# A change to a kernel

A Trainium2 kernel in Tile. Each change is traced through the code before it is run; then its result is given, and at the end why.

## The inputs

The reference program's inputs, by name, type and shape:

~~~text
x: float32 [64, 64, 128]
ctx_1024: float32 [64, 64, 128]
mask_BxSx1_ff1: float32 [64, 64, 1]
mask_BxSx1024_bf0: bool [64, 64, 128]
mask_Bx1xSxS2_if1: int32 [64, 1, 64, 64]
mask_Bx1xSxS2_ik0: int32 [64, 1, 64, 64]
L0_xattn_content_bias: float32 [16, 64]
L0_xattn_position_bias: float32 [16, 64]
L0_xattn_Wq: float32 [128, 1024]
L0_xattn_Wk: float32 [128, 1024]
L0_xattn_Wv: float32 [128, 1024]
L0_xattn_Wr: float32 [128, 1024]
L0_xattn_Wo: float32 [1024, 128]
L0_xattn_ln1_g: float32 [128]
L0_xattn_ln1_b: float32 [128]
L0_xattn_W1: float32 [128, 512]
L0_xattn_b1: float32 [512]
L0_xattn_W2: float32 [512, 128]
L0_xattn_b2: float32 [128]
L0_xattn_ln2_g: float32 [128]
L0_xattn_ln2_b: float32 [128]
L1_xattn_msa_Wv: float32 [8, 8]
L1_xattn_msa_Wk: float32 [8, 8]
L1_xattn_msa_Wq: float32 [8, 8]
L1_xattn_msa_Wo: float32 [128, 128]
L1_xattn_msa_bo: float32 [128]
L1_xattn_ca_Wv: float32 [8, 8]
L1_xattn_ca_Wk: float32 [8, 8]
L1_xattn_ca_Wq: float32 [8, 8]
L1_xattn_ca_Wo: float32 [128, 128]
L1_xattn_ca_bo: float32 [128]
L1_xattn_ff_W1: float32 [512, 128]
L1_xattn_ff_b1: float32 [512]
L1_xattn_ff_W2: float32 [128, 512]
L1_xattn_ff_b2: float32 [128]
L1_xattn_ln1_g: float32 [128]
L1_xattn_ln1_b: float32 [128]
L1_xattn_ln2_g: float32 [128]
L1_xattn_ln2_b: float32 [128]
L1_xattn_ln3_g: float32 [128]
L1_xattn_ln3_b: float32 [128]
L2_xattn_Wt: float32 [128, 128]
L2_xattn_bt: float32 [128]
L2_xattn_Wv: float32 [128, 128]
L2_xattn_bv: float32 [128]
L2_xattn_Wg: float32 [128, 256]
L2_xattn_bg: float32 [128]
L2_xattn_gamma: float32 [128]
L2_xattn_beta: float32 [128]
L3_xattn_sa_ln_g: float32 [128]
L3_xattn_sa_ln_b: float32 [128]
L3_xattn_sa_in_w: float32 [384, 128]
L3_xattn_sa_in_b: float32 [384]
L3_xattn_sa_out_w: float32 [128, 128]
L3_xattn_sa_out_b: float32 [128]
L3_xattn_ca_q_ln_g: float32 [128]
L3_xattn_ca_q_ln_b: float32 [128]
L3_xattn_ca_kv_ln_g: float32 [128]
L3_xattn_ca_kv_ln_b: float32 [128]
L3_xattn_ca_in_w: float32 [384, 128]
L3_xattn_ca_in_b: float32 [384]
L3_xattn_ca_out_w: float32 [128, 128]
L3_xattn_ca_out_b: float32 [128]
L3_xattn_moe_ln_g: float32 [128]
L3_xattn_moe_ln_b: float32 [128]
L3_xattn_router_w: float32 [8, 128]
L3_xattn_router_b: float32 [8]
L3_xattn_e_fc1_w: float32 [8, 512, 128]
L3_xattn_e_fc1_b: float32 [8, 512]
L3_xattn_e_fc2_w: float32 [8, 128, 512]
L3_xattn_e_fc2_b: float32 [8, 128]
~~~

## The kernel

This version passes the check below. Parts that the changes do not touch are left out, as marked.

~~~python
from contextlib import ExitStack
import concourse.bass as bass
import concourse.tile as tile
from concourse import mybir
from concourse.masks import make_identity
from concourse._compat import with_exitstack
F32 = mybir.dt.float32
I32 = mybir.dt.int32
U8 = mybir.dt.uint8
AF = mybir.ActivationFunctionType
ALU = mybir.AluOpType
AX = mybir.AxisListType
P = 128
B = 64
S = 64
D = 128
NB = 8
T = NB * S
NBLK = T // P
NG = B // NB
NP = 8
NE = 8
NFC = 4
NEG = -1.0e30
EPS = 1e-5
_C = {}
_n = 0
for _name, _w in [
    ("cb", 8), ("pb", 8), ("l0_b1", 4), ("npm", 32), ("l1_b1", 4), ("bt", 1), ("bv", 1),
    ("sa_g", 1), ("sa_b", 1), ("cq_g", 1), ("cq_b", 1), ("ckv_g", 1), ("ckv_b", 1),
    ("moe_g", 1), ("moe_b", 1), ("sa_in_b", 3), ("ca_in_b", 3), ("fc1_b", 32),
]:
    _C[_name] = (_n, _n + _w)
    _n += _w
NCOL = _n
_ROWS = [
# ... lines 37 to 41 left out
_R = {name: i * P for i, name in enumerate(_ROWS)}
_RB = len(_ROWS) * P
NROW = _RB + NE
@with_exitstack
def kernel_body(ctx: ExitStack, tc: tile.TileContext, a: dict, out: bass.AP):
    nc = tc.nc
    const = ctx.enter_context(tc.tile_pool(name="const", bufs=1))
    dram = ctx.enter_context(tc.tile_pool(name="dram", bufs=5, space=bass.MemoryType.DRAM))
    pools = {}
    def ctile(shape, name, dtype=F32):
        return const.tile(shape, dtype, tag=name, name=name)
    def wtile(shape, tag, bufs, dtype=F32):
        return pools["work"].tile(shape, dtype, tag=tag, bufs=bufs, name=tag)
    def pmm(name="mm"):
        return pools["psm"].tile([P, 512], F32, tag="mm", name=name)
    class stage:
        def __init__(self, name, **psum):
            self.name, self.psum = name, psum
        def __enter__(self):
            self.stack = ExitStack()
            enter = self.stack.enter_context
            pools["work"] = enter(tc.tile_pool(name=f"{self.name}_work", bufs=2))
            for k, n in self.psum.items():
                pools[k] = enter(tc.tile_pool(name=f"{self.name}_{k}", bufs=n, space=bass.MemoryType.PSUM))
        def __exit__(self, *e):
            self.stack.close()
    def v3(ap, n):
        return ap.rearrange("p (a b) -> p a b", a=n)
    def last(ap, n):
        return ap.unsqueeze(2).to_broadcast([ap.shape[0], ap.shape[1], n])
    def mid(ap, n):
        return ap.unsqueeze(1).to_broadcast([ap.shape[0], n, ap.shape[1]])
    def drive(work):
        running, wait, at = [], 0, 0
        while at < len(work) or running:
            if at < len(work) and wait <= 0:
                start, wait = work[at]
                running.append(start())
                at += 1
            wait -= 1
            for gen in list(running):
                if next(gen, "end") == "end":
                    running.remove(gen)
    cols = ctile([P, NCOL], "cols")
    nc.sync.dma_start(cols, a["cols"])
    def col(name, i=0):
        at = _C[name][0] + i
        return cols[:, at : at + 1]
    rows = ctile([P, NROW], "rows")
    def row(name, n=P):
        at = _R[name] if name != "rb" else _RB
        return rows[:, at : at + n]
    ident = ctile([P, P], "ident")
    make_identity(nc, ident[:, :])
    nhalf = ctile([P, NBLK], "nhalf")
    nc.gpsimd.memset(nhalf, -0.5)
    xs = [ctile([P, T], f"x{g}") for g in range(NG)]
    def transpose4(src):
        pt = pmm("tr4")
        for k in range(NBLK):
            nc.tensor.transpose(pt[:, k * P : (k + 1) * P], src[:, k * P : (k + 1) * P], ident)
        return pt
    def turned(src, tag="T", bufs=5):
        pt = transpose4(src)
        t = wtile([P, T], tag, bufs)
        nc.scalar.copy(t, pt)
        return t
    def normalise(dst, src, npm=None):
        st = wtile([P, NBLK, 6], "st6", 4)
        mv = wtile([P, NBLK, 2], "mv", 4)
        rs = wtile([P, NBLK], "rs", 4)
        for k in range(NBLK):
            nc.vector.bn_stats(st[:, k, :], src[:, k * P : (k + 1) * P])
        for k in range(NBLK):
            nc.vector.bn_aggr(mv[:, k, :], st[:, k, :])
        nc.vector.tensor_scalar(
            rs, mv[:, :, 1:2].rearrange("p a b -> p (a b)"), EPS, None, ALU.add
        )
        nc.gpsimd.tensor_tensor(rs, rs, nhalf, ALU.pow)
        if npm is not None:
            nc.gpsimd.tensor_tensor(rs, rs, npm, ALU.mult)
        if npm is None:
            nm = wtile([P, NBLK], "nmr", 4)
            nc.vector.scalar_tensor_tensor(
                nm, mv[:, :, 0:1].rearrange("p a b -> p (a b)"), -1.0, rs, op0=ALU.mult, op1=ALU.mult
            )
        yield
        for k in range(NBLK):
            ks = slice(k * P, (k + 1) * P)
            if npm is None:
                nc.scalar.activation(
                    dst[:, ks], src[:, ks], AF.Identity, scale=rs[:, k : k + 1], bias=nm[:, k : k + 1]
                )
            else:
                nc.vector.tensor_scalar(
                    dst[:, ks], src[:, ks], mv[:, k, 0:1], rs[:, k : k + 1], ALU.subtract, ALU.mult
                )
    def affine(dst, src, g, b, npm=None):
        nc.gpsimd.tensor_tensor(v3(dst[:, :], NBLK), v3(src[:, :], NBLK), mid(row(g), NBLK), ALU.mult)
        if npm is None:
            nc.gpsimd.tensor_tensor(v3(dst[:, :], NBLK), v3(dst[:, :], NBLK), mid(row(b), NBLK), ALU.add)
        else:
            for k in range(NBLK):
                nc.vector.scalar_tensor_tensor(
                    dst[:, k * P : (k + 1) * P], row(b), npm[:, k : k + 1],
                    dst[:, k * P : (k + 1) * P], op0=ALU.mult, op1=ALU.add,
                )
    def add_row(t, r):
        r = row(r) if isinstance(r, str) else r
        nc.gpsimd.tensor_tensor(v3(t[:, :], NBLK), v3(t[:, :], NBLK), mid(r, NBLK), ALU.add)
    def project(srcT, w):
        ps = pmm("proj")
        nc.tensor.matmul(ps if srcT.ndim == 2 else v3(ps[:, :], NB), lhsT=w, rhs=srcT, start=True, stop=True)
        return ps
    def tokens_by(srcT, w, n=1):
        ps = pmm("tok")
        for k in range(NBLK):
            for c in range(n):
                nc.tensor.matmul(
                    ps[:, k * P : (k + 1) * P],
                    lhsT=srcT(c)[:, k * P : (k + 1) * P],
                    rhs=w(c),
                    start=(c == 0),
                    stop=(c == n - 1),
                )
        return ps
    def hidden(srcT, w1, b1, hs, cs):
        for c in cs:
            ps = project(srcT, w1[:, c * P : (c + 1) * P])
            h = wtile([P, T], "h1", 6)
            if c % 2:
                nc.scalar.activation(h, ps, AF.Relu, bias=col(b1, c))
            else:
                nc.vector.tensor_scalar(h, ps, col(b1, c), 0.0, ALU.add, ALU.max)
            hs.append(h)
    def first_layer():
        wq0 = wtile([P, 1024], "wq0", 1)
        wk0 = wtile([P, 1024], "wk0", 1)
        wv0 = wtile([P, 1024], "wv0", 1)
        wo0 = wtile([P, NP, D], "wo0", 1)
        rT = wtile([P, NP, P], "rT", 1)
        w1_0 = wtile([P, 512], "w1_0", 1)
        w2_0 = wtile([P, NFC, D], "w2_0", 1)
        wr0 = [wtile([P, 512], "h1", 6) for _ in range(2)]
        peT = wtile([P, P], "peT", 1)
        pb8 = wtile([P, NP], "pb8", 1)
        cb8 = wtile([P, NP], "cb8", 1)
        nc.sync.dma_start(wq0, a["wq0"])
        nc.scalar.dma_start(peT, a["peT"])
        for h in range(2):
            nc.scalar.dma_start(wr0[h], a["wr0"][:, h * 512 : (h + 1) * 512])
        pb, cb = (cols[:, _C[k][0] : _C[k][1]] for k in ("pb", "cb"))
        nc.vector.tensor_scalar(pb8, pb, 0.125, None, ALU.mult)
        nc.vector.tensor_scalar(cb8, cb, 0.125, None, ALU.mult)
        groups = {}
        def load(g):
            kv = wtile([P, NB, 2, S], "kv", 3)
            for j, name in ((1, "xT"), (0, "ctxT")):
                nc.sync.dma_start(
                    kv[:, :, j, :],
                    a[name][:, g * T : (g + 1) * T].rearrange("d (b i) -> d b i", i=S),
                )
            m8 = wtile([P, NBLK, P], "m8", 1, U8)
            maskb = wtile([P, NBLK, P], "mb0", 2)
            nc.sync.dma_start(
                m8, a["mask0"][g * NB : (g + 1) * NB].rearrange("(k b) q j -> (b q) k j", b=2)
            )
            nc.vector.tensor_scalar(maskb, m8, NEG, None, ALU.mult)
            groups[g] = {"kv": kv, "maskb": maskb}
# ... lines 211 to 223 left out
        def rel(p, q):
# ... lines 225 to 246 left out
            scr = dram.tile([8, P * (P + 1)], F32, tag="scr", name="scr")
# ... lines 248 to 260 left out
        def keys(p, kv):
            kT = wtile([P, NB, P], "kT0", 3)
            for hb in range(2):
                hs = slice(4 * hb, 4 * hb + 4)
                psk = pmm("psk")
                nc.tensor.matmul(
                    psk, lhsT=wk0[:, p * P : (p + 1) * P],
                    rhs=kv[:, hs, :, :].rearrange("p b c i -> p (b c i)"),
                    start=True, stop=True,
                )
                nc.scalar.copy(kT[:, hs, :], v3(psk[:, :], 4))
            return kT
# ... lines 273 to 305 left out
                nm = wtile([P, NBLK], "nm", 6)
# ... lines 307 to 318 left out
        def weights_turned(ss):
            pTs = []
            for r in range(2):
                pt = pmm("pt0")
                for k in range(NBLK):
                    nc.tensor.transpose(pt[:, k * P : (k + 1) * P], ss[r][:, k, :], ident)
                pT = wtile([P, T], "pT", 4)
                nc.vector.tensor_copy(pT, pt)
                pTs.append(pT)
            return pTs
        def products(pTs, v):
            av = pmm("av0")
            for b in range(NB):
                for r in range(2):
                    rp = slice(64 * r, 64 * r + 64)
                    nc.tensor.matmul(
                        av[rp, b * S : (b + 1) * S],
                        lhsT=v[:, b, rp],
                        rhs=pTs[r][:, b * S : (b + 1) * S],
                        start=True,
                        stop=True,
                    )
            cx = wtile([P, T], "cx", 2)
            nc.vector.tensor_copy(cx, av)
            return cx
# ... lines 344 to 364 left out
        held = {}
        ends = []
        REL, KEY, SOFT, VAL = 5, 3, 2, 1
        for t in range(-REL, n):
# ... lines 369 to 388 left out
            if live:
                g, p = divmod(t, NP)
                if p == 0:
                    acc = pools["psa"].tile([P, T], F32, tag="acc", name="acc")
# ... lines 393 to 409 left out
    def other_layers():
# ... lines 411 to 419 left out
        fc2b = wtile([NE, D], "fc2b", 1)
# ... lines 421 to 445 left out
        for i, name in enumerate(("sa_in_b", "ca_in_b")):
            nc.vector.tensor_scalar(bkm[:, i, :], m4, col(name, 1), None, ALU.mult)
        obias = wtile([P, 2, D], "obias", 1)
        bvb = wtile([P, 2, P], "bvb", 1)
        for i, name in enumerate(("sa_in_b", "ca_in_b")):
            nc.vector.tensor_copy(bvb[:, i, :], col(name, 2).to_broadcast([P, P]))
            pob = pmm("pob")
            nc.tensor.matmul(pob[:, 0:D], lhsT=bvb[:, i, :], rhs=wo3[:, i, :], start=True, stop=True)
            nc.vector.tensor_tensor(
                obias[:, i, :], pob[:, 0:D], row(("sa_ob", "ca_ob")[i]), ALU.add
            )
        desc = wtile([P, NE], "desc", 1)
        for e in range(NE):
            nc.gpsimd.memset(desc[:, e : e + 1], float(NE - e))
        vbs = [wtile([P, NB, 8, 18], f"vb{i}", 1) for i in range(3)]
        turn = [0]
        for vb in vbs:
            nc.gpsimd.memset(vb, 0.0)
            nc.gpsimd.memset(vb[0:64, :, :, 8:9], 1.0)
            nc.gpsimd.memset(vb[64:128, :, :, 17:18], 1.0)
        cts = {}
        def ctx_of(g, phase):
            key = (g, phase)
            if key not in cts:
                ct = wtile([P, NB, S], "ctx", 4)
                nc.sync.dma_start(
                    ct, a["ctxT"][:, g * T : (g + 1) * T].rearrange("d (b i) -> d b i", i=S)
                )
                cts[key] = ct
            return cts[key]
        def load_mask(g, name):
            mi = wtile([P, NBLK, S], "mi", 2, I32)
            nc.sync.dma_start(
                mi, a[name][g * NB : (g + 1) * NB].rearrange("(r t) o q k -> (t q) (r o) k", t=2)
            )
            mb = wtile([P, NBLK, S], "mb", 3)
            nc.vector.tensor_scalar(mb, mi, 0.0, NEG, ALU.is_equal, ALU.mult)
            return mb
        def small_heads(qT, kvT, wq, wk, wv, wo, scale, bias=None, maskb=None):
            psk = project(kvT, wk)
# ... lines 486 to 505 left out
            vb = None
            def scores(hb):
                sc = [pmm("sc") for _ in range(4)]
                for pl in range(2):
# ... lines 510 to 540 left out
            def values():
# ... lines 542 to 555 left out
                for jj in range(2):
                    pp = slice(64 * jj, 64 * jj + 64)
                    dst = vb[pp, :, :, 9 * jj : 9 * jj + 8]
                    src = psv[pp, :].rearrange("p (b h e) -> p b h e", b=NB, e=8)
                    nc.scalar.copy(dst, src)
                return vb
            def turn_weights(u):
                for gl in range(2):
                    n = 2 * u + gl
                    s = ss.pop(n)
                    pt = pmm("pt")
                    for i in range(4):
                        nc.tensor.transpose(
                            pt[:, i * P : (i + 1) * P],
                            s[:, 2 * i : 2 * i + 2, :].rearrange("p j k -> p (j k)"),
                            ident,
                        )
                    pT = wtile([P, 512], "pT", 8)
                    nc.scalar.activation(pT, pt, AF.Exp, scale=scale)
                    pTs[n] = pT
            def products(hb):
                av = pmm("av")
                for pl in range(2):
                    for g in range(4):
                        for s2 in range(2):
                            at = pl * 144 + (2 * g + s2) * 18
                            for b2 in range(2):
                                src = (2 * pl + s2) * P + b2 * S
                                nc.tensor.matmul(
                                    av[64 * b2 : 64 * b2 + 64, at : at + 18],
                                    lhsT=pTs[4 * hb + g][:, src : src + S],
                                    rhs=vb[:, 4 * hb + 2 * pl + b2, 2 * g + s2, :],
                                    start=True,
                                    stop=True,
                                )
                av4 = av[:, 0:288].rearrange("p (k c) -> p k c", c=9)
                rec = wtile([P, 32], "rec", 4)
                nc.vector.reciprocal(rec, av4[:, :, 8:9].rearrange("p k c -> p (k c)"))
                nc.vector.tensor_tensor(
                    o[:, hb * 256 : (hb + 1) * 256].rearrange("p (k c) -> p k c", c=8),
                    av4[:, :, 0:8],
                    last(rec[:, :], 8),
                    ALU.mult,
                )
# ... lines 600 to 618 left out
            yield tokens_by(lambda c: oT, lambda c: wo)
        def residual_ln(x, ps, g, b):
            z = wtile([P, T], "z", 3)
            nc.vector.tensor_tensor(z, ps, x, ALU.add)
            yield from normalise(z, z)
            affine(x, z, g, b)
        def attention(*args, **kw):
            ps = None
            for ps in small_heads(*args, **kw):
                if ps is None:
                    yield
            return ps
        sc1 = 1.0 / float(D) ** 0.5
        sc3 = 1.0 / float(8) ** 0.5
        def self1(g):
            x = xs[g]
            mb = load_mask(g, "mask_tgt")
            xT = turned(x)
            add_row(x, "msa_bo")
            yield
            ps = yield from attention(
                xT[:, :], v3(xT[:, :], NB), bd[:, 2, :], bd[:, 1, :], bd[:, 0, :], wo1[:, 0, :], sc1, maskb=mb
            )
            yield from residual_ln(x, ps, "l1_g1", "l1_be1")
        def cross1(g):
            x = xs[g]
            mb = load_mask(g, "mask_src")
            ct = ctx_of(g, 1)
            yT = turned(x)
            add_row(x, "ca_bo")
            yield
            ps = yield from attention(
                yT[:, :], ct, bd[:, 5, :], bd[:, 4, :], bd[:, 3, :], wo1[:, 1, :], sc1, maskb=mb
            )
            yield from residual_ln(x, ps, "l1_g2", "l1_be2")
        def forward1(g):
            x = xs[g]
            yT = turned(x)
            add_row(x, "ff_b2")
            yield
            hs = []
            hidden(yT, ff1, "l1_b1", hs, range(2))
            yield
            hidden(yT, ff1, "l1_b1", hs, range(2, 4))
            yield
            ps = tokens_by(lambda c: hs[c], lambda c: ff2[:, c, :], NFC)
            yield from residual_ln(x, ps, "l1_g3", "l1_be3")
        def layer2(g):
# ... lines 667 to 670 left out
            pool = wtile([P, NB], "pool", 2)
            nc.vector.tensor_reduce(pool, ct, axis=AX.X, op=ALU.add)
            nc.vector.tensor_scalar(pool, pool, 1.0 / S, None, ALU.mult)
            yield
            pv = pmm("pv")
            nc.tensor.matmul(pv[0:NB, 0:D], lhsT=pool, rhs=wv, start=True, stop=True)
            vp = wtile([NB, D], "vp", 3)
            nc.vector.tensor_tensor(vp, pv[0:NB, 0:D], row("l2_bv")[0:NB, :], ALU.add)
            pv2 = pmm("pv2")
            nc.tensor.matmul(pv2[:, 0:NB], lhsT=wv, rhs=pool, start=True, stop=True)
            vpT = wtile([P, NB], "vpT", 2)
            nc.vector.tensor_scalar(vpT, pv2[:, 0:NB], col("bv"), None, ALU.add)
            ptp = project(xT, wt)
            tpT = wtile([P, T], "T", 5)
            nc.scalar.activation(tpT, ptp, AF.Identity, bias=col("bt"))
            yield
            pa = pmm("pa")
            nc.tensor.matmul(pa[0:NB, :], lhsT=vpT, rhs=tpT, start=True, stop=True)
            eye = last(ident[0:NB, 0:NB], S)
            rwd = wtile([NB, NB, S], "rwd", 2)
            nc.vector.tensor_tensor(rwd, v3(pa[0:NB, :], NB), eye, ALU.mult)
            ag = wtile([NB, S], "ag", 2)
            nc.vector.tensor_reduce(ag, rwd.rearrange("p b l -> p l b"), axis=AX.X, op=ALU.add)
            yield
            am = wtile([NB, 2], "am", 2)
            nc.vector.tensor_reduce(am[:, 0:1], ag, axis=AX.X, op=ALU.max)
            nc.vector.tensor_scalar(ag, ag, am[:, 0:1], None, ALU.subtract)
            nc.scalar.activation(ag, ag, AF.Exp, scale=2.0, accum_out=am[:, 1:2])
            yield
            nc.vector.reciprocal(am[:, 1:2], am[:, 1:2])
            nc.vector.tensor_scalar(ag, ag, am[:, 1:2], None, ALU.mult)
            nc.vector.tensor_tensor(rwd, mid(ag[:, :], NB), eye, ALU.mult)
            rw2 = rwd.rearrange("p b l -> p (b l)")
            yield
            pw = pmm("pw")
            nc.tensor.matmul(pw, lhsT=vp, rhs=rw2, start=True, stop=True)
            wvT = wtile([P, T], "T", 5)
            nc.scalar.copy(wvT, pw)
            pw2 = pmm("pw2")
            for k in range(NBLK):
                nc.tensor.matmul(
                    pw2[:, k * P : (k + 1) * P], lhsT=rw2[:, k * P : (k + 1) * P], rhs=vp, start=True, stop=True
                )
            wvt = wtile([P, T], "oT", 2)
            nc.scalar.copy(wvt, pw2)
            yield
            pg = tokens_by(lambda c: (tpT, wvT)[c], lambda c: (wgt, wgv)[c], 2)
            gt = wtile([P, T], "z", 3)
            nc.vector.tensor_tensor(v3(gt[:, :], NBLK), v3(pg[:, :], NBLK), mid(row("l2_bg"), NBLK), ALU.add)
            yield
            nc.scalar.activation(gt, gt, AF.Tanh, scale=0.5)
            nc.vector.tensor_scalar(gt, gt, 0.5, 0.5, ALU.mult, ALU.add)
            nc.gpsimd.tensor_tensor(gt, gt, wvt, ALU.mult)
            yield
            nc.vector.tensor_tensor(gt, gt, x, ALU.add)
            yield from normalise(gt, gt)
            affine(x, gt, "l2_ga", "l2_be")
        def ln_turned(src, g, b, dst=None):
            z = wtile([P, T], "z", 3)
            yield from normalise(z, src)
            yield
            pt = transpose4(z)
            t = wtile([P, T], "T", 5) if dst is None else dst
            nc.scalar.activation(t, pt, AF.Identity, scale=col(g), bias=col(b))
            return t
        def self3(g):
            x = xs[g]
            qT = yield from ln_turned(x, "sa_g", "sa_b")
            add_row(x, obias[:, 0, :])
            yield
            ps = yield from attention(
                qT[:, :], v3(qT[:, :], NB), in3[:, 0, 0:D], in3[:, 0, D : 2 * D], in3[:, 0, 2 * D :],
                wo3[:, 0, :], sc3, bias=0,
            )
            nc.vector.tensor_tensor(x, ps, x, ALU.add)
        def cross3(g):
            x = xs[g]
            ct = ctx_of(g, 3)
            pc = transpose4(ct.rearrange("p b i -> p (b i)"))
            cz = wtile([P, T], "cz", 2)
            nc.scalar.copy(cz, pc)
            yield
            kvT = yield from ln_turned(cz, "ckv_g", "ckv_b")
            yield
            qT = yield from ln_turned(x, "cq_g", "cq_b")
            add_row(x, obias[:, 1, :])
            yield
            ps = yield from attention(
                qT[:, :], v3(kvT[:, :], NB), in3[:, 1, 0:D], in3[:, 1, D : 2 * D], in3[:, 1, 2 * D :],
                wo3[:, 1, :], sc3, bias=1,
            )
            nc.vector.tensor_tensor(x, ps, x, ALU.add)
            yield
            hT = pools["mid"].tile([P, T], F32, tag=f"hT{g}", name=f"hT{g}")
            yield from ln_turned(x, "moe_g", "moe_b", hT)
            yield
            gates = router(g, hT)
            yield
            pgt = pmm("pgt")
            for k in range(NBLK):
                nc.tensor.transpose(pgt[0:NE, k * P : (k + 1) * P], gates[:, k, :], ident)
            gT = wtile([NE, T], "gT", 2)
            nc.vector.tensor_copy(gT, pgt[0:NE, :])
            yield
            pb = tokens_by(lambda c: gT, lambda c: fc2b)
            nc.vector.tensor_tensor(x, pb, x, ALU.add)
            done[g] = hT, gates
        def router(g, hT):
            pl = pmm("pl")
            for k in range(NBLK):
                nc.tensor.matmul(
                    pl[:, k * NE : (k + 1) * NE], lhsT=hT[:, k * P : (k + 1) * P], rhs=rw, start=True, stop=True
                )
            lg = wtile([P, NBLK, NE], "lg", 1)
            nc.vector.tensor_tensor(lg, v3(pl[:, 0 : NBLK * NE], NBLK), mid(row("rb", NE), NBLK), ALU.add)
            tops, hots = [], []
            cand = wtile([P, NBLK, NE], "cand", 1)
            ci = wtile([P, NBLK], "ci", 1)
            for n in range(2):
                top = wtile([P, NBLK], f"top{n}", 1)
                hot = wtile([P, NBLK, NE], f"hot{n}", 1)
                nc.vector.tensor_reduce(top, lg, axis=AX.X, op=ALU.max)
                nc.vector.tensor_tensor(cand, lg, last(top[:, :], NE), ALU.is_equal)
                nc.vector.tensor_tensor(cand, cand, mid(desc[:, :], NBLK), ALU.mult)
                nc.vector.tensor_reduce(ci, cand, axis=AX.X, op=ALU.max)
                nc.vector.tensor_tensor(hot, cand, last(ci[:, :], NE), ALU.is_equal)
                if n == 0:
                    nc.vector.scalar_tensor_tensor(lg, hot, NEG, lg, op0=ALU.mult, op1=ALU.add)
                tops.append(top)
                hots.append(hot)
            e2 = wtile([P, NBLK], "e2", 1)
            g1 = wtile([P, NBLK], "g1", 1)
            nc.vector.tensor_tensor(e2, tops[1], tops[0], ALU.subtract)
            nc.scalar.activation(e2, e2, AF.Exp)
            nc.vector.tensor_scalar(g1, e2, 1.0, None, ALU.add)
            nc.vector.reciprocal(g1, g1)
            nc.vector.tensor_tensor(e2, e2, g1, ALU.mult)
            gates = pools["mid"].tile([P, NBLK, NE], F32, tag=f"gates{g}", name=f"gates{g}")
            nc.vector.tensor_tensor(gates, hots[0], last(g1[:, :], NE), ALU.mult)
            nc.vector.tensor_tensor(hots[1], hots[1], last(e2[:, :], NE), ALU.mult)
            nc.vector.tensor_tensor(gates, gates, hots[1], ALU.add)
            return gates
        work = []
        for phase, lag in ((self1, 4), (cross1, 4), (forward1, 2), (layer2, 2), (self3, 4), (cross3, 4)):
            work += [((lambda f=phase, g=g: f(g)), lag) for g in range(NG)]
        drive(work)
    def experts():
        for e in range(NE):
            f1 = wtile([P, 512], "fc1", 2)
            f2 = wtile([P, NFC, D], "fc2", 2)
            nc.sync.dma_start(f1, a["fc1"][e])
            nc.sync.dma_start(f2, a["fc2"][e].rearrange("(f c) d -> c f d", c=P))
            for g in range(NG):
                x = xs[g]
                hT, gates = done[g]
                hs = []
                for c in range(NFC):
                    ps = project(hT, f1[:, c * P : (c + 1) * P])
                    h = wtile([P, T], "h1", 8)
                    nc.scalar.activation(h, ps, AF.Gelu, bias=col("fc1_b", e * NFC + c))
                    hs.append(h)
                po = tokens_by(lambda c: hs[c], lambda c: f2[:, c, :], NFC)
                for k in range(NBLK):
                    ks = slice(k * P, (k + 1) * P)
                    nc.vector.scalar_tensor_tensor(
                        x[:, ks], po[:, ks], gates[:, k, e : e + 1], x[:, ks], op0=ALU.mult, op1=ALU.add
                    )
                if e == NE - 1:
                    nc.sync.dma_start(
                        out[g * NBLK : (g + 1) * NBLK].rearrange("k p d -> p k d"), v3(x[:, :], NBLK)
                    )
    done = {}
    with stage("l0", psm=7, psa=1):
        first_layer()
    pools["mid"] = ctx.enter_context(tc.tile_pool(name="mid", bufs=1))
    with stage("att", psm=8):
        other_layers()
    with stage("moe", psm=8):
        experts()
def kernel(**inputs):
    import numpy as np
    import concourse.bacc as _bacc
    from concourse.bass_utils import run_bass_kernel_spmd as _run
    i = {k: np.asarray(v) for k, v in inputs.items()}
    L0, L1, L2, L3 = ({k[9:]: v for k, v in i.items() if k.startswith(f"L{n}_xattn_")} for n in range(4))
    def by_part(v):
        return np.asarray(v).reshape(-1, P).T
    c = {
        "cb": by_part(L0["content_bias"]), "pb": by_part(L0["position_bias"]),
# ... lines 860 to 881 left out
    arrays = {
# ... lines 883 to 892 left out
        "bd": np.stack([np.tile(L1[n].T, (16, 1)) for n in names], axis=1),
# ... lines 894 to 903 left out
    aps = {
        k[3:]: nc.dram_tensor(k, v.shape, mybir.dt.from_np(v.dtype), kind="ExternalInput").ap()
        for k, v in arrays.items()
    }
    out = nc.dram_tensor("out_0", (B * S // P, P, D), F32, kind="ExternalOutput").ap()
# ... lines 909 to 913 left out
~~~

## The check

Each version is built for the chip and then run in the instruction-level simulator with its race detector on. The run must end, and the outputs must be finite and agree with the reference within bounds. A version can fail by a data race, a semaphore race, a deadlock, NaN or inf, wrong values, a read of memory that it has not written, or a refusal by the build. The simulator fills memory that was never written with NaN and refuses most reads of bytes that still belong to an earlier tile. Tile gives a tile its slot at its first write; tiles of one tag take their slots in the order in which the code first writes them, while other ready work may be reordered; a deadlock over slots is found when the kernel is built. The race detector takes semaphore waits and drains, with what follows from them, as order. Queue order serves between TensorE's matmuls and transposes, except in the row-tile case below; on another engine it does not order a compute instruction's write after an earlier compute instruction's read, whatever the distance. It also counts as data races, when nothing orders them, two engines on one PSUM bank and 32-partition quadrant, reads included; two matmuls from different row tiles of one tiling mode into one bank and quadrant; and two Pool instructions in which different Q7 cores both read or both write the same 16 partitions, the cores being counted from each operand's start partition. A wait on an engine's compute instruction covers its earlier compute instructions. Most reads of SBUF or PSUM bytes last written under another tensor's name are refused, padding included.

## Change 1, to the kernel above

~~~diff
--- before.py
+++ after.py
@@ -2,11 +2,12 @@
 import concourse.bass as bass
 import concourse.tile as tile
 from concourse import mybir
-from concourse.masks import make_identity
+from concourse.masks import make_identity, make_upper_triangular
 from concourse._compat import with_exitstack
 F32 = mybir.dt.float32
 I32 = mybir.dt.int32
 U8 = mybir.dt.uint8
+U32 = mybir.dt.uint32
 AF = mybir.ActivationFunctionType
 ALU = mybir.AluOpType
 AX = mybir.AxisListType
@@ -21,6 +22,9 @@
 NP = 8
 NE = 8
 NFC = 4
+REGION = B * S // P + 1
+NSLOT = 2 * B * S // P + NE
+ROWW = D + 4
 NEG = -1.0e30
 EPS = 1e-5
 _C = {}
@@ -96,17 +100,17 @@
     nhalf = ctile([P, NBLK], "nhalf")
     nc.gpsimd.memset(nhalf, -0.5)
     xs = [ctile([P, T], f"x{g}") for g in range(NG)]
-    def transpose4(src):
+    def transpose4(src, width=D):
         pt = pmm("tr4")
         for k in range(NBLK):
-            nc.tensor.transpose(pt[:, k * P : (k + 1) * P], src[:, k * P : (k + 1) * P], ident)
+            nc.tensor.transpose(pt[:, k * P : (k + 1) * P], src[:, k * width : k * width + D], ident)
         return pt
-    def turned(src, tag="T", bufs=5):
+    def turned(src, tag="T", bufs=4):
         pt = transpose4(src)
         t = wtile([P, T], tag, bufs)
         nc.scalar.copy(t, pt)
         return t
-    def normalise(dst, src, npm=None):
+    def normalise(dst, src, npm=None, width=D):
         st = wtile([P, NBLK, 6], "st6", 4)
         mv = wtile([P, NBLK, 2], "mv", 4)
         rs = wtile([P, NBLK], "rs", 4)
@@ -130,7 +134,8 @@
             ks = slice(k * P, (k + 1) * P)
             if npm is None:
                 nc.scalar.activation(
-                    dst[:, ks], src[:, ks], AF.Identity, scale=rs[:, k : k + 1], bias=nm[:, k : k + 1]
+                    dst[:, k * width : k * width + D], src[:, ks], AF.Identity,
+                    scale=rs[:, k : k + 1], bias=nm[:, k : k + 1],
                 )
             else:
                 nc.vector.tensor_scalar(
@@ -146,6 +151,12 @@
                     dst[:, k * P : (k + 1) * P], row(b), npm[:, k : k + 1],
                     dst[:, k * P : (k + 1) * P], op0=ALU.mult, op1=ALU.add,
                 )
+    LANDED = mybir.DependencyInfo(mybir.DependencyClass.Sync, mybir.DependencyReason.DATA)
+    def value(engine, ap, most):
+        return nc.values_load(
+            ap, engines=[engine.engine], min_val=0, max_val=most,
+            skip_runtime_bounds_check_because="the table is made of counts and clamped to this range",
+        )
     def add_row(t, r):
         r = row(r) if isinstance(r, str) else r
         nc.gpsimd.tensor_tensor(v3(t[:, :], NBLK), v3(t[:, :], NBLK), mid(r, NBLK), ALU.add)
@@ -168,7 +179,7 @@
     def hidden(srcT, w1, b1, hs, cs):
         for c in cs:
             ps = project(srcT, w1[:, c * P : (c + 1) * P])
-            h = wtile([P, T], "h1", 6)
+            h = wtile([P, T], "h1", 4)
             if c % 2:
                 nc.scalar.activation(h, ps, AF.Relu, bias=col(b1, c))
             else:
@@ -182,7 +193,7 @@
         rT = wtile([P, NP, P], "rT", 1)
         w1_0 = wtile([P, 512], "w1_0", 1)
         w2_0 = wtile([P, NFC, D], "w2_0", 1)
-        wr0 = [wtile([P, 512], "h1", 6) for _ in range(2)]
+        wr0 = [wtile([P, 512], "h1", 4) for _ in range(2)]
         peT = wtile([P, P], "peT", 1)
         pb8 = wtile([P, NP], "pb8", 1)
         cb8 = wtile([P, NP], "cb8", 1)
@@ -457,7 +468,31 @@
         desc = wtile([P, NE], "desc", 1)
         for e in range(NE):
             nc.gpsimd.memset(desc[:, e : e + 1], float(NE - e))
-        vbs = [wtile([P, NB, 8, 18], f"vb{i}", 1) for i in range(3)]
+        tri = wtile([P, P], "tri", 1)
+        make_upper_triangular(nc, tri[:, :], diag=False)
+        ones = wtile([P, P], "ones", 1)
+        nc.gpsimd.memset(ones, 1.0)
+        toki = wtile([P, NG * NBLK], "toki", 1, I32)
+        nc.gpsimd.iota(toki, pattern=[[P, NG * NBLK]], base=B * S, channel_multiplier=1)
+        tok = wtile([P, NG * NBLK], "tok", 1)
+        nc.vector.tensor_copy(tok, toki)
+        bases = {0: wtile([P, NE], "base0", 1)}
+        basei = wtile([P, NE], "basei", 1, I32)
+        nc.gpsimd.iota(basei, pattern=[[REGION * P, NE]], base=0, channel_multiplier=0)
+        nc.vector.tensor_copy(bases[0], basei)
+        pad = wtile([P, ROWW], "pad", 1)
+        padi = wtile([P, 1], "padi", 1, I32)
+        nc.gpsimd.iota(padi, pattern=[[0, 1]], base=2 * B * S, channel_multiplier=1)
+        nc.gpsimd.memset(pad, 0.0)
+        nc.vector.tensor_copy(pad[:, D : D + 1], padi)
+        nc.gpsimd.memset(pad[:, D + 1 : D + 2], -1.0)
+        for e in range(NE + 1):
+            n = REGION if e < NE else 1
+            nc.sync.dma_start(
+                hrows[e * REGION * P : (e * REGION + n) * P, :].rearrange("(k p) c -> p k c", p=P),
+                mid(pad[:, :], n),
+            )
+        vbs = [wtile([P, NB, 8, 18], f"vb{i}", 1) for i in range(2)]
         turn = [0]
         for vb in vbs:
             nc.gpsimd.memset(vb, 0.0)
@@ -467,7 +502,7 @@
         def ctx_of(g, phase):
             key = (g, phase)
             if key not in cts:
-                ct = wtile([P, NB, S], "ctx", 4)
+                ct = wtile([P, NB, S], "ctx", 3)
                 nc.sync.dma_start(
                     ct, a["ctxT"][:, g * T : (g + 1) * T].rearrange("d (b i) -> d b i", i=S)
                 )
@@ -570,7 +605,7 @@
                             s[:, 2 * i : 2 * i + 2, :].rearrange("p j k -> p (j k)"),
                             ident,
                         )
-                    pT = wtile([P, 512], "pT", 8)
+                    pT = wtile([P, 512], "pT", 7)
                     nc.scalar.activation(pT, pt, AF.Exp, scale=scale)
                     pTs[n] = pT
             def products(hb):
@@ -681,7 +716,7 @@
             vpT = wtile([P, NB], "vpT", 2)
             nc.vector.tensor_scalar(vpT, pv2[:, 0:NB], col("bv"), None, ALU.add)
             ptp = project(xT, wt)
-            tpT = wtile([P, T], "T", 5)
+            tpT = wtile([P, T], "T", 4)
             nc.scalar.activation(tpT, ptp, AF.Identity, bias=col("bt"))
             yield
             pa = pmm("pa")
@@ -704,7 +739,7 @@
             yield
             pw = pmm("pw")
             nc.tensor.matmul(pw, lhsT=vp, rhs=rw2, start=True, stop=True)
-            wvT = wtile([P, T], "T", 5)
+            wvT = wtile([P, T], "T", 4)
             nc.scalar.copy(wvT, pw)
             pw2 = pmm("pw2")
             for k in range(NBLK):
@@ -730,7 +765,7 @@
             yield from normalise(z, src)
             yield
             pt = transpose4(z)
-            t = wtile([P, T], "T", 5) if dst is None else dst
+            t = wtile([P, T], "T", 4) if dst is None else dst
             nc.scalar.activation(t, pt, AF.Identity, scale=col(g), bias=col(b))
             return t
         def self3(g):
@@ -747,7 +782,7 @@
             x = xs[g]
             ct = ctx_of(g, 3)
             pc = transpose4(ct.rearrange("p b i -> p (b i)"))
-            cz = wtile([P, T], "cz", 2)
+            cz = wtile([P, T], "cz", 1)
             nc.scalar.copy(cz, pc)
             yield
             kvT = yield from ln_turned(cz, "ckv_g", "ckv_b")
@@ -761,88 +796,264 @@
             )
             nc.vector.tensor_tensor(x, ps, x, ALU.add)
             yield
-            hT = pools["mid"].tile([P, T], F32, tag=f"hT{g}", name=f"hT{g}")
-            yield from ln_turned(x, "moe_g", "moe_b", hT)
-            yield
-            gates = router(g, hT)
-            yield
-            pgt = pmm("pgt")
-            for k in range(NBLK):
-                nc.tensor.transpose(pgt[0:NE, k * P : (k + 1) * P], gates[:, k, :], ident)
-            gT = wtile([NE, T], "gT", 2)
-            nc.vector.tensor_copy(gT, pgt[0:NE, :])
-            yield
-            pb = tokens_by(lambda c: gT, lambda c: fc2b)
-            nc.vector.tensor_tensor(x, pb, x, ALU.add)
-            done[g] = hT, gates
-        def router(g, hT):
+            zx = wtile([P, NBLK, ROWW], "zx", 2)
+            yield from normalise(zx.rearrange("p k c -> p (k c)"), x, width=ROWW)
+            yield
+            pt = transpose4(zx.rearrange("p k c -> p (k c)"), ROWW)
+            hT = wtile([P, T], "T", 4)
+            nc.scalar.activation(hT, pt, AF.Identity, scale=col("moe_g"), bias=col("moe_b"))
+            yield
+            yield from router(g, hT, x, zx)
+        def router(g, hT, x, zx):
             pl = pmm("pl")
             for k in range(NBLK):
                 nc.tensor.matmul(
                     pl[:, k * NE : (k + 1) * NE], lhsT=hT[:, k * P : (k + 1) * P], rhs=rw, start=True, stop=True
                 )
-            lg = wtile([P, NBLK, NE], "lg", 1)
+            lg = wtile([P, NBLK, NE], "lg", 2)
             nc.vector.tensor_tensor(lg, v3(pl[:, 0 : NBLK * NE], NBLK), mid(row("rb", NE), NBLK), ALU.add)
             tops, hots = [], []
-            cand = wtile([P, NBLK, NE], "cand", 1)
-            ci = wtile([P, NBLK], "ci", 1)
+            cand = wtile([P, NBLK, NE], "cand", 2)
+            ci = wtile([P, NBLK], "ci", 2)
             for n in range(2):
-                top = wtile([P, NBLK], f"top{n}", 1)
-                hot = wtile([P, NBLK, NE], f"hot{n}", 1)
+                top = wtile([P, NBLK], f"top{n}", 2)
+                hot = wtile([P, NBLK, NE], f"hot{n}", 2)
                 nc.vector.tensor_reduce(top, lg, axis=AX.X, op=ALU.max)
                 nc.vector.tensor_tensor(cand, lg, last(top[:, :], NE), ALU.is_equal)
                 nc.vector.tensor_tensor(cand, cand, mid(desc[:, :], NBLK), ALU.mult)
                 nc.vector.tensor_reduce(ci, cand, axis=AX.X, op=ALU.max)
                 nc.vector.tensor_tensor(hot, cand, last(ci[:, :], NE), ALU.is_equal)
                 if n == 0:
+                    nc.vector.tensor_scalar(
+                        zx[:, :, D + 1 : D + 2].rearrange("p k c -> p (k c)"), ci, -1.0, float(NE),
+                        ALU.mult, ALU.add,
+                    )
                     nc.vector.scalar_tensor_tensor(lg, hot, NEG, lg, op0=ALU.mult, op1=ALU.add)
                 tops.append(top)
                 hots.append(hot)
-            e2 = wtile([P, NBLK], "e2", 1)
-            g1 = wtile([P, NBLK], "g1", 1)
+            yield
+            both = wtile([P, NBLK, NE], "both", 2)
+            nc.vector.tensor_tensor(both, hots[0], hots[1], ALU.add)
+            pr = pmm("pr")
+            b2 = both.rearrange("p k e -> p (k e)")
+            nc.tensor.matmul(pr[:, 0 : NBLK * NE], lhsT=tri, rhs=b2, start=True, stop=True)
+            nc.tensor.matmul(pr[:, 64 : 64 + NBLK * NE], lhsT=ones, rhs=b2, start=True, stop=True)
+            e2 = wtile([P, NBLK], "e2", 2)
+            g1 = wtile([P, NBLK], "g1", 2)
             nc.vector.tensor_tensor(e2, tops[1], tops[0], ALU.subtract)
             nc.scalar.activation(e2, e2, AF.Exp)
+            before = wtile([P, NBLK, NE], "before", 2)
+            nc.vector.tensor_copy(before[:, 0, :], bases[g])
+            for k in range(NBLK):
+                if k + 1 < NBLK:
+                    dst = before[:, k + 1, :]
+                else:
+                    dst = bases[g + 1] = endbase if g == NG - 1 else wtile([P, NE], "base", 2)
+                nc.vector.tensor_tensor(
+                    dst, before[:, k, :], pr[:, 64 + k * NE : 64 + (k + 1) * NE], ALU.add
+                )
+            nc.vector.tensor_tensor(before, before, v3(pr[:, 0 : NBLK * NE], NBLK), ALU.add)
+            yield
             nc.vector.tensor_scalar(g1, e2, 1.0, None, ALU.add)
             nc.vector.reciprocal(g1, g1)
             nc.vector.tensor_tensor(e2, e2, g1, ALU.mult)
-            gates = pools["mid"].tile([P, NBLK, NE], F32, tag=f"gates{g}", name=f"gates{g}")
+            def meta(c):
+                return zx[:, :, D + c : D + c + 1].rearrange("p k c -> p (k c)")
+            nc.vector.tensor_copy(meta(0), tok[:, g * NBLK : (g + 1) * NBLK])
+            nc.vector.tensor_copy(meta(2), e2)
+            nc.vector.tensor_tensor(meta(3), g1, e2, ALU.subtract)
+            for n in range(2):
+                nc.vector.tensor_tensor(cand, hots[n], before, ALU.mult)
+                to = wtile([P, NBLK], "to", 4, U32)
+                nc.vector.tensor_reduce(ci, cand, axis=AX.X, op=ALU.add)
+                nc.vector.tensor_copy(to, ci)
+                for k in range(NBLK):
+                    sc = nc.gpsimd.indirect_dma_start(
+                        out=hrows[:, :], out_offset=bass.IndirectOffsetOnAxis(ap=to[:, k : k + 1], axis=0),
+                        in_=zx[:, k, :], in_offset=None,
+                    )
+                    tc.add_to_no_dep_group("rows", sc.ins)
+                    if done["scatters"]:
+                        tc.declare_no_dep(sc.ins, group="rows", reason="each row has one writer")
+                    done["scatters"].append(sc.ins)
+            yield
+            gates = wtile([P, NBLK, NE], "gates", 2)
             nc.vector.tensor_tensor(gates, hots[0], last(g1[:, :], NE), ALU.mult)
             nc.vector.tensor_tensor(hots[1], hots[1], last(e2[:, :], NE), ALU.mult)
             nc.vector.tensor_tensor(gates, gates, hots[1], ALU.add)
-            return gates
+            yield
+            pgt = pmm("pgt")
+            for k in range(NBLK):
+                nc.tensor.transpose(pgt[0:NE, k * P : (k + 1) * P], gates[:, k, :], ident)
+            gT = wtile([NE, T], "gT", 2)
+            nc.vector.tensor_copy(gT, pgt[0:NE, :])
+            yield
+            pb = tokens_by(lambda c: gT, lambda c: fc2b)
+            nc.vector.tensor_tensor(x, pb, x, ALU.add)
+        fb = cols[:, _C["fc1_b"][0] : _C["fc1_b"][1]].rearrange("p (e c) -> p c e", c=NFC)
+        pfb = pmm("pfb")
+        for c in range(NFC):
+            nc.tensor.transpose(pfb[0:NE, c * P : (c + 1) * P], fb[:, c, :], ident)
+        nc.vector.tensor_copy(fc1bT, v3(pfb[0:NE, :], NFC))
         work = []
         for phase, lag in ((self1, 4), (cross1, 4), (forward1, 2), (layer2, 2), (self3, 4), (cross3, 4)):
             work += [((lambda f=phase, g=g: f(g)), lag) for g in range(NG)]
         drive(work)
+        done["base"] = bases[NG]
     def experts():
-        for e in range(NE):
-            f1 = wtile([P, 512], "fc1", 2)
-            f2 = wtile([P, NFC, D], "fc2", 2)
-            nc.sync.dma_start(f1, a["fc1"][e])
-            nc.sync.dma_start(f2, a["fc2"][e].rearrange("(f c) d -> c f d", c=P))
-            for g in range(NG):
-                x = xs[g]
-                hT, gates = done[g]
-                hs = []
-                for c in range(NFC):
-                    ps = project(hT, f1[:, c * P : (c + 1) * P])
-                    h = wtile([P, T], "h1", 8)
-                    nc.scalar.activation(h, ps, AF.Gelu, bias=col("fc1_b", e * NFC + c))
-                    hs.append(h)
-                po = tokens_by(lambda c: hs[c], lambda c: f2[:, c, :], NFC)
-                for k in range(NBLK):
-                    ks = slice(k * P, (k + 1) * P)
-                    nc.vector.scalar_tensor_tensor(
-                        x[:, ks], po[:, ks], gates[:, k, e : e + 1], x[:, ks], op0=ALU.mult, op1=ALU.add
-                    )
-                if e == NE - 1:
-                    nc.sync.dma_start(
-                        out[g * NBLK : (g + 1) * NBLK].rearrange("k p d -> p k d"), v3(x[:, :], NBLK)
-                    )
-    done = {}
+        base = done["base"]
+        cnt = wtile([P, NE], "cnt", 1)
+        nc.vector.tensor_tensor(cnt, base, start, ALU.subtract)
+        cmp = wtile([P, NE, REGION - 1], "cmp", 1)
+        nc.vector.tensor_tensor(
+            cmp, last(cnt[:, :], REGION - 1), mid(limit[:, :], NE), ALU.is_gt
+        )
+        nb = wtile([P, NE], "nb", 1)
+        nc.vector.tensor_reduce(nb, cmp, axis=AX.X, op=ALU.add)
+        cum = wtile([P, NE], "cum", 1)
+        nc.vector.tensor_copy(cum[:, 0:1], nb[:, 0:1])
+        for e in range(1, NE):
+            nc.vector.tensor_tensor(cum[:, e : e + 1], cum[:, e - 1 : e], nb[:, e : e + 1], ALU.add)
+        past = wtile([P, NSLOT, NE], "past", 1)
+        nc.vector.tensor_tensor(past, last(index[:, :], NE), mid(cum[:, :], NSLOT), ALU.is_ge)
+        eb = wtile([P, NSLOT], "eb", 1)
+        nc.vector.tensor_reduce(eb, past, axis=AX.X, op=ALU.add)
+        nc.vector.tensor_tensor(past, past, mid(nb[:, :], NSLOT), ALU.mult)
+        jb = wtile([P, NSLOT], "jb", 1)
+        nc.vector.tensor_reduce(jb, past, axis=AX.X, op=ALU.add)
+        nc.vector.tensor_tensor(jb, index, jb, ALU.subtract)
+        rb = wtile([P, NSLOT], "rb", 1)
+        nc.vector.scalar_tensor_tensor(rb, eb, float(REGION), jb, op0=ALU.mult, op1=ALU.add)
+        nc.vector.tensor_scalar(rb, rb, float(NE * REGION), float(P), ALU.min, ALU.mult)
+        table = wtile([1, 2, NSLOT], "table", 1, I32)
+        nc.vector.tensor_copy(table[:, 0, :], rb[0:1, :])
+        nc.vector.tensor_scalar(
+            table[:, 1, :], eb[0:1, :], float(NE - 1), 1024.0, ALU.min, ALU.mult
+        )
+        hot = wtile([NE, NSLOT], "hotb", 1)
+        nc.vector.tensor_scalar(hot, eb[0:NE, :], lane[0:NE, :], None, ALU.is_equal)
+        pb = pmm("pb")
+        for c in range(NFC):
+            nc.tensor.matmul(
+                pb[:, c * NSLOT : (c + 1) * NSLOT], lhsT=fc1bT[:, c, :], rhs=hot, start=True, stop=True
+            )
+        hb = wtile([P, NFC, NSLOT], "hbias", 1)
+        nc.vector.tensor_copy(hb, v3(pb[:, 0 : NFC * NSLOT], NFC))
+        held = {}
+        def load(i):
+            rows_in = wtile([P, ROWW], "rin", 8)
+            at = value(nc.sync, table[0:1, 0, i : i + 1], NE * REGION * P)
+            ld = nc.sync.dma_start(rows_in, hrows[bass.ds(at, P), :])
+            for sc in done["scatters"]:
+                tc.add_manual_dep(ld.ins, sc.name, LANDED, reason="all rows are in place")
+            held[i] = {"in": rows_in}
+        def turn(i):
+            h = held[i]
+            rows_in = h["in"]
+            pt = pmm("xt")
+            nc.tensor.transpose(pt[:, 0:P], rows_in[:, 0:D], ident)
+            h["x"] = wtile([P, P], "xT", 3)
+            nc.vector.tensor_scalar(h["x"], pt[:, 0:P], col("moe_g"), col("moe_b"), ALU.mult, ALU.add)
+            m = wtile([P, 2], "m", 6)
+            h["to"] = wtile([P, 1], "to", 6, U32)
+            nc.vector.tensor_tensor(m[:, 0:1], rows_in[:, D + 1 : D + 2], eb[:, i : i + 1], ALU.is_equal)
+            nc.vector.tensor_scalar(
+                h["to"], m[:, 0:1], float(-B * S), rows_in[:, D : D + 1], ALU.mult, ALU.add
+            )
+            nc.vector.tensor_scalar(
+                m[:, 1:2], m[:, 0:1], rows_in[:, D + 3 : D + 4], rows_in[:, D + 2 : D + 3], ALU.mult, ALU.add
+            )
+            h["gate"] = m[:, 1:2]
+        def first(i):
+            h = held[i]
+            h["e"] = value(nc.tensor, table[0:1, 1, i : i + 1], (NE - 1) * 1024)
+            ps = pmm("f1")
+            nc.tensor.matmul(ps, lhsT=h["x"], rhs=fcw[:, bass.ds(h["e"], 512)], start=True, stop=True)
+            h["u"] = wtile([P, 512], "u", 3)
+            nc.vector.tensor_copy(h["u"], ps)
+        def hidden_turned(i):
+            h = held[i]
+            pt = pmm("ht")
+            for c in range(NFC):
+                nc.tensor.transpose(pt[:, c * P : (c + 1) * P], h["u"][:, c * P : (c + 1) * P], ident)
+            h["h"] = wtile([P, 512], "hT", 3)
+            for c in range(NFC):
+                nc.scalar.activation(
+                    h["h"][:, c * P : (c + 1) * P], pt[:, c * P : (c + 1) * P], AF.Gelu,
+                    bias=hb[:, c, i : i + 1],
+                )
+        def second(i):
+            h = held.pop(i)
+            po = pmm("f2")
+            for c in range(NFC):
+                nc.tensor.matmul(
+                    po[:, 0:D], lhsT=h["h"][:, c * P : (c + 1) * P],
+                    rhs=fcw[:, bass.ds(h["e"] + (512 + c * D), D)],
+                    start=(c == 0), stop=(c == NFC - 1),
+                )
+            y = wtile([P, D], "y", 6)
+            nc.vector.tensor_scalar(y, po[:, 0:D], h["gate"], None, ALU.mult)
+            st = nc.gpsimd.indirect_dma_start(
+                out=yrows[:, :], out_offset=bass.IndirectOffsetOnAxis(ap=h["to"], axis=0),
+                in_=y, in_offset=None, bounds_check=2 * B * S - 1, oob_is_err=False,
+            )
+            tc.add_to_no_dep_group("results", st.ins)
+            if results:
+                tc.declare_no_dep(st.ins, group="results", reason="each row has one writer")
+            results.append(st.ins)
+        results = []
+        for t in range(-4, NSLOT + 2):
+            if t + 4 < NSLOT:
+                load(t + 4)
+            if 0 <= t - 1 < NSLOT:
+                hidden_turned(t - 1)
+            if 0 <= t < NSLOT:
+                first(t)
+            if 0 <= t - 2 < NSLOT:
+                second(t - 2)
+            if 0 <= t + 1 < NSLOT:
+                turn(t + 1)
+        for g in range(NG):
+            ys = []
+            for k in range(2):
+                y = wtile([P, NBLK, D], f"yk{k}", 3)
+                at = k * B * S + g * T
+                ld = (nc.sync, nc.scalar)[k].dma_start(
+                    y, yrows[at : at + T, :].rearrange("(k p) d -> p k d", p=P)
+                )
+                for st in results:
+                    tc.add_manual_dep(ld.ins, st.name, LANDED, reason="all results are in place")
+                ys.append(y)
+            o = wtile([P, NBLK, D], "o", 3)
+            nc.gpsimd.tensor_tensor(o, ys[0], v3(xs[g][:, :], NBLK), ALU.add)
+            nc.vector.tensor_tensor(o, o, ys[1], ALU.add)
+            nc.sync.dma_start(out[g * NBLK : (g + 1) * NBLK].rearrange("k p d -> p k d"), o)
+    done = {"scatters": []}
     with stage("l0", psm=7, psa=1):
         first_layer()
     pools["mid"] = ctx.enter_context(tc.tile_pool(name="mid", bufs=1))
+    def mtile(shape, name, dtype=F32):
+        return pools["mid"].tile(shape, dtype, tag=name, name=name)
+    hrows = dram.tile([(NE * REGION + 1) * P, ROWW], F32, tag="hrows", name="hrows", bufs=1)
+    yrows = dram.tile([2 * B * S, D], F32, tag="yrows", name="yrows", bufs=1)
+    fcw = mtile([P, NE * 1024], "fcw")
+    for e in range(NE):
+        nc.scalar.dma_start(fcw[:, e * 1024 : e * 1024 + 512], a["fc1"][e])
+        nc.scalar.dma_start(
+            v3(fcw[:, e * 1024 + 512 : (e + 1) * 1024], NFC), a["fc2"][e].rearrange("(f c) d -> c f d", c=P)
+        )
+    start = mtile([P, NE], "start")
+    limit = mtile([P, REGION - 1], "limit")
+    index = mtile([P, NSLOT], "index")
+    lane = mtile([P, 1], "lane")
+    for dst, step, n, mult in (
+        (start, REGION * P, NE, 0), (limit, P, REGION - 1, 0), (index, 1, NSLOT, 0), (lane, 0, 1, 1)
+    ):
+        it = mtile([P, n], f"iota{n}", I32)
+        nc.gpsimd.iota(it, pattern=[[step, n]], base=0, channel_multiplier=mult)
+        nc.vector.tensor_copy(dst, it)
+    endbase = mtile([P, NE], "endbase")
+    fc1bT = mtile([NE, NFC, P], "fc1bT")
     with stage("att", psm=8):
         other_layers()
     with stage("moe", psm=8):
~~~

### Trace

1. The hunks, in order.
- Constants: REGION = 33, NSLOT = 72, ROWW = 132.
- `transpose4` and `normalise` gain a row pitch.
- Tag depths fall: T 5 to 4, h1 6 to 4, ctx 4 to 3, pT 8 to 7, cz 2 to 1, vbs 3 to 2.
- New `value` (register loads) and `LANDED`.
- New tables `tri`, `ones`, `tok`, `bases`, `pad`, and nine DMAs filling `hrows`.
- `cross3` and `router`: zx rows, counts in `pr`, indirect scatters into `hrows`.
- `experts` is rewritten over 72 slots, with register-held starts, scatters into `yrows` and a final gather.
- The mid pool gains `fcw` and small tables, and loses hT and gates.

2. Does every `hrows` byte have a writer before it is read? The pad loop covers e = 0..7 with 33*128 rows each, then e = 8 with 128: 8*4224 + 128 = 33920, the height of `hrows`. `pad` is zeroed over 132 columns, column 128 becomes 8192 + p and column 129 becomes -1. In a zx row, columns 0..127 come from `normalise`, 129 from the `n == 0` branch, and 128, 130, 131 from `meta(0)`, `meta(2)`, `meta(3)`, all ahead of the scatter in code order. All bytes are written.

3. Do scatter indices collide? `tri` without the diagonal gives partition m the sum of `both` over k < m, and `ones` gives the block total. `before[:, k+1, :]` is `before[:, k, :]` plus block k's total, and the last goes to `bases[g+1]`. For g = 0, block 0, expert 3, the base is 3*4224 = 12672. A region receives at most 4096 rows of its 4224. Counts are small integers in fp32, so exact. Indices are unique, which answers the Trainium skill's DMA warning that a repeated destination index in one scatter loses a write.

4. Is `bases[g+1]` made before router g+1 reads it? cross3 starts four ticks apart, and the same generator point is reached four ticks later. The last group uses `endbase`, in the mid pool, so it outlives the att stage. Closed.

5. Are scatters ordered after the pads? The first scatter is in the group without `declare_no_dep`, so it keeps its order after the pad DMAs. Later ones are exempt only against the group "rows", and stand behind it on the Pool queue, whose wait on the pad semaphores has then been met. Between scatters no order is needed, by step 3. DMAs on one queue are not ordered by completion, and the reader is tied to each one: `for sc in done["scatters"]: tc.add_manual_dep(ld.ins, sc.name, LANDED, ...)` names all 64 for every load.

6. The slot table. `cmp` counts limits 0, 128 .. 3968 below the count, so nb = ceil(cnt/128). The sum is at most 64 + 7 = 71, below 72. For a spare slot eb = 8, and rb is clamped to 264*128 = 33792; 33792 + 128 = 33920 is in bounds. For slot 0 with nb[0] = 8, eb = 0, jb = 0, row 0. For slot 10, cum[0] = 8 gives eb = 1, jb = 2, row (33+2)*128 if nb[1] exceeds 2. The weight start is min(eb,7)*1024; 7168 + 512 + 384 + 128 = 8192, the width of `fcw`.

7. Destinations in `yrows`. `to` = m*(-4096) + (4096 + token): the first choice goes to token, the second to 4096 + token. A pad row has m = 0, since -1 never equals eb, giving 8192 + p, beyond `bounds_check=2*B*S - 1` and dropped. All 8192 rows get exactly one write, so the gather reads no unwritten byte. The gates: column 130 is e2 and column 131 is g1 - e2, so m = 1 gives g1 and m = 0 gives e2. Both are right. The gather waits on all results by its own manual dependencies.

8. Does the bias survive the routing? `pfb` turns `fb[:, c, :]` into [8,128] pieces; `hot` [8,72] selects one expert per slot, so `hb[:, c, i]` is that expert's bias. For eb = 8 it is zero, harmless. Columns 4*72 = 288 fit one bank. The weights needed no change of layout: fc1 is [128,512], fc2 as before.

9. PSUM in `pr`: two single matmuls at columns 0..31 and 64..95, each start=True. The second clears the bits of the bank, but nothing accumulates later, and data stays by the skill's PSUM page. Vector reads follow PE waits. In `second`, one group alone uses its bank through four accumulating matmuls.

10. Can the shallower T lock up? In layer2, taking the hidden head as one xT without a yield, tpT lives ticks 1 to 6, wvT 5 to 6, with lag 2. At tick 5 the live ones are tp0, tp1, x2, then wv0: four. tp2 needs a slot; x2 is released by the `ptp` matmul, which does not need tp2. Then `pg` frees tp0 and wv0 before x3 in code order. With slots taken from the free ones, four suffice, exactly. The head of layer2 is partly left out.

11. h1 with 4: forward1 writes two at tick 1, two at tick 2, and reads all at tick 3, ahead of the next group's first pair, which runs later in the same tick. Enough. wr0 takes two slots in the l0 stage; its last reader is left out.

12. pT with 7: `products(0)` needs four tiles and none of the last ones, so it can free slots even if later tiles wait. Its call order is left out. cz with 1: its readers are the statistics and activations of one group, done before the next arrives four ticks on. vbs with 2: the index expression is in `values`, partly left out.

13. zx with 2: first written by activation at tick a, scattered at a + 4, so two cover the lag. cand, hot, lg live at most a + 2 to a + 5, with the next group at a + 6.

14. Expert pipeline slots: x 3, u 3, hT 3; u is written at t and read at t+1, hT written at t+1 and read at t+2. m and to live about four trips of six. rin: loaded at t-4, last read by `turn` at t-1, so about four of eight. No cycle. The register `e` is read on PE for `first` and again in `second` two trips later; `value` returns a loaded value per slot, not a reused one.

15. Operand legality. Pool ops touch no PSUM. `o` on Pool reads SBUF. Offsets are U32 written by VectorE into SBUF. Scatters are issued from GpSimd, as indirect DMAs require. The new HWDGE loads have no cast: all F32. Space: mid gains 32 KiB for `fcw`, loses 17 KiB; att gives back about 16 KiB and adds about 10 KiB. No total can be formed from the printed lines.

16. Nothing certain was found. Remaining risks are the tight T depth, space in att, and lines left out. The riskiest new access is the register-addressed load of `hrows` after 64 unordered scatters, closed by `tc.add_manual_dep(ld.ins, sc.name, LANDED, ...)`. The forecast is that the version passes.

Verdict before the run: it passes the check (chance of passing: 70 in 100).

### Result

The version passed the check. It also gave the right result on a Trainium2 chip.

## Why change 1 passed

A near version failed with a data race:

~~~text
RaceCondition: Single-core race (core 0)
WRITE(yrows_8714) without proper synchronization with prior op WRITE(yrows_8714) that updates DMASW3_49 to 272, but this WRITE only waited on DMASW3_49 >= 256. Both are SDMA packets (numbered per (queue, engine) ring, over the whole run, in the order their producers registered them): prior is packet #131 on SWDGE queue 0 (qPoolDynamic) engine 2; current is packet #132 on SWDGE queue 0 (qPoolDynamic) engine 2: same ring (engine 2), but no packet from #131 up to (not including) #132 carries DMB or WB, and a bit on the later packet itself orders nothing before it. Remedy: DMB or WB on the earlier [cut]
[cut]
~~~

From that version to this one:

~~~diff
--- before.py
+++ after.py
@@ -996,5 +996,5 @@
             st = nc.gpsimd.indirect_dma_start(
                 out=yrows[:, :], out_offset=bass.IndirectOffsetOnAxis(ap=h["to"], axis=0),
-                in_=y, in_offset=None,
+                in_=y, in_offset=None, bounds_check=2 * B * S - 1, oob_is_err=False,
             )
             tc.add_to_no_dep_group("results", st.ins)
@@ -1036,5 +1036,5 @@
         return pools["mid"].tile(shape, dtype, tag=name, name=name)
     hrows = dram.tile([(NE * REGION + 1) * P, ROWW], F32, tag="hrows", name="hrows", bufs=1)
-    yrows = dram.tile([2 * B * S + P, D], F32, tag="yrows", name="yrows", bufs=1)
+    yrows = dram.tile([2 * B * S, D], F32, tag="yrows", name="yrows", bufs=1)
     fcw = mtile([P, NE * 1024], "fcw")
     for e in range(NE):
~~~

The place most likely to break was the result scatter in `second`. All scatters after the first are freed of mutual order by `tc.declare_no_dep(st.ins, group="results", reason="each row has one writer")`, so that reason must be literally true.

For real rows it is: a first choice goes to its token, a second to 4096 + token, each once. Pad rows keep `m` = 0, because -1 never equals `eb`, so `to` is column `D` of the pad row unchanged, which is 8192 + p. Every slot with pad rows, and every spare slot, takes its numbers from that same range of 128.

Here `yrows` has `2 * B * S` = 8192 rows, and `bounds_check=2 * B * S - 1, oob_is_err=False` drops every index above 8191. Pad rows write nothing, so each row written has one writer.

The near version had 128 more rows and no bound, so pad rows of different slots landed on the same spare rows. Its message names two writes of `yrows_8714`, with the later one waiting for `DMASW3_49 >= 256` where 272 was needed. The message gives no row, but only the scatters in `second` write `yrows`, each real row has one writer, and the repair that passed changes only what becomes of the pad rows, so the two are scatters of pad rows. The deciding rule, that two unordered DMA writes to the same bytes race even on one ring, comes from the message; the DMA page likewise says nothing orders them but the completion semaphore.

The trace in hindsight. Step 7 decided it: pad rows give 8192 + p, "beyond `bounds_check=2*B*S - 1` and dropped", and every row gets one write. Step 16 ranks the `hrows` load as riskiest, while the near version failed on the `yrows` scatters.

In step 15 "loses 17 KiB" is right: hT was 8 tiles of 512 floats, 16 KiB, and gates 8 of 32 floats, 1 KiB. Its "adds about 10 KiB" is too high: the new and deepened tiles of the att stage in the diff come to about 7.6 KiB per partition. The error is on the safe side and did not bear on the forecast.

Steps 10, 11 and 12 rested partly on left-out lines. The pass settles the doubts about T depth, pT, vbs and space for the build.

To carry over. When scatters are declared independent because each row has one writer, work out the index that padding rows produce, and check that those rows are dropped or have distinct destinations.
